# A change to a kernel

A Trainium2 kernel in raw Bass. Each change is traced through the code before it is run; then its result is given, and at the end why.

## The inputs

From the reference program:

~~~python
kernel_name = 'mk_hybrid_d1_jaxref_r8_8b4b0c'
~~~

The reference program's inputs, by name, type and shape:

~~~text
L0_attn_a_query: float32 [4, 512, 256]
L0_attn_a_key: float32 [2, 256, 256]
L0_attn_a_value: float32 [2, 256, 256]
L0_attn_a_Wqkv: float32 [768, 256]
L0_attn_a_Wproj: float32 [256, 256]
L0_attn_a_bproj: float32 [256]
L0_attn_b_Wq: float32 [256, 2048]
L0_attn_b_Wk: float32 [256, 2048]
L0_attn_b_Wv: float32 [256, 2048]
L0_attn_b_Wb: float32 [256, 16]
L0_attn_b_bb: float32 [16]
L0_attn_b_Wg: float32 [256, 2048]
L0_attn_b_Wo: float32 [2048, 256]
L0_attn_b_qconv_w: float32 [2048, 4]
L0_attn_b_qconv_b: float32 [2048]
L0_attn_b_kconv_w: float32 [2048, 4]
L0_attn_b_kconv_b: float32 [2048]
L0_attn_b_qn_w: float32 [128]
L0_attn_b_qn_b: float32 [128]
L0_attn_b_kn_w: float32 [128]
L0_attn_b_kn_b: float32 [128]
L0_ffn_w1: float32 [256, 256]
L0_ffn_w3: float32 [256, 256]
L0_ffn_w2: float32 [256, 256]
L0_ffn_wr: float32 [8, 256]
~~~

## The kernel

This version passes the check below. Parts that the changes do not touch are left out, as marked.

~~~python
# ... lines 1 to 5 stand in the diff
F32R = mybir.dt.float32r
ALU = mybir.AluOpType
ACT = mybir.ActivationFunctionType
AX = mybir.AxisListType
P = 128
EPS = 1e-5
NB, SEQ, D = 4, 512, 256
KD = D // P
NT = NB * SEQ // P
TPB = SEQ // P
NH, HN = 16, 16
SLOT = 32
HPG = P // HN
STACK = 3 * HN
# ... lines 20 to 29 stand in the diff
        return ctx.enter_context(nc.sbuf_tensor(f"ln_{name}_{tag}", shape, F32))
    stats = sb("stats", [P, tiles, 6])
    mean_var = sb("mean_var", [P, tiles, 2])
# ... lines 33 to 36 left out
    stats_done, aggregated, half_set, eps_added, rstd_ready, normed, transposed, hi_done, lo_done = (
        semaphore(f"ln_{s}_{tag}") for s in ("stats_done", "aggregated", "half_set", "eps_added", "rstd_ready",
                                             "normed", "transposed", "hi_done", "lo_done"))
    def statistics(dve, g):
        for n in range(g * group, (g + 1) * group):
            dve.bn_stats(stats[:, n, :], x_tok[:, n, :]).then_inc(stats_done, 1)
# ... lines 43 to 45 left out
    def constants(pool):
        pool.memset(minus_half[:], -0.5).then_inc(half_set, 1)
        pool.wait_ge(half_set, 1)
    def deviations(pool, g):
        c = slice(g * group, (g + 1) * group)
        pool.wait_ge(aggregated, (g + 1) * group)
        pool.tensor_scalar(var_eps[:, c], mean_var[:, c, 1], EPS, None, ALU.add).then_inc(eps_added, 1)
        pool.wait_ge(eps_added, g + 1)
        pool.tensor_tensor(rstd[:, c], var_eps[:, c], minus_half[:], ALU.pow).then_inc(rstd_ready, 1)
    def normalise(dve, g):
# ... lines 56 to 58 left out
        for t in range(group):
            n = g * group + t
            dve.tensor_scalar(xn[:, g % 2, t, :], x_tok[:, n, :], mean_var[:, n, 0:1], rstd[:, n:n + 1],
                              ALU.subtract, ALU.mult).then_inc(normed, 1)
    def transpose(pe, g):
        pe.wait_ge(normed, (g + 1) * group)
        if g >= turns:
            pe.wait_ge(lo_done, KD * (g - turns + 1))
# ... lines 67 to 71 left out
    def high_parts(act, g):
        act.wait_ge(transposed, g + 1)
        for k in range(KD):
            act.activation(xn_hi[:, k, g * cols:(g + 1) * cols], xt[g % turns][k][:], ACT.Copy).then_inc(hi_done, 1)
    def low_parts(dve, g):
        for k in range(KD):
            dve.wait_ge(hi_done, g * KD + k + 1)
# ... lines 79 to 86 stand in the diff
        xt = [[ctx.enter_context(nc.psum_tensor(f"ln_xt{i}{k}_a", [P, SEQ], F32)) for k in range(KD)]
              for i in range(2)]
        ln = layer_norm(nc, ctx, semaphore, "a", x_tok, ident, xn_hi, xn_lo, xt, NT, TPB)
        x_loaded = [semaphore(f"x_loaded{b}") for b in range(NB)]
        w_loaded, ident_zero, ident_ready, set_up, w_hi_ready, w_lo_ready = (semaphore(n) for n in (
            "w_loaded", "ident_zero", "ident_ready", "set_up", "w_hi_ready", "w_lo_ready"))
        block = ctx.enter_context(nc.Block())
        @block.sync
        def _(sp):
# ... lines 96 to 98 left out
            for dst, src in loads:
                sp.dma_start(dst, src).then_inc(w_loaded, 16)
            sp.wait_ge(w_loaded, 16 * len(loads))
        @block.gpsimd
        def _(pool):
            pool.memset(ident[:], 0.0).then_inc(ident_zero, 1)
# ... lines 105 to 117 left out
        def _(dve):
# ... lines 119 to 127 left out
            dve.wait_ge(w_hi_ready, 1)
            dve.tensor_tensor(w_lo[:], w_raw, f32(w_hi[:]), ALU.subtract).then_inc(w_lo_ready, 1)
# ... lines 130 to 136 left out
        def _(act):
            for g in range(NB):
                ln.high_parts(act, g)
                if g == 1:
                    act.wait_ge(w_loaded, 16 * len(loads))
                    act.activation(w_hi[:], w_raw, ACT.Copy).then_inc(w_hi_ready, 1)
def softmax_attention(nc, semaphore, w_hi, w_lo, k_stack, v_tok, bias_rows, x_tok, xn_hi, xn_lo, ident, ctx_tok):
# ... lines 144 to 149 left out
    with ExitStack() as ctx:
        def sb(name, shape, dt=F32):
            return ctx.enter_context(nc.sbuf_tensor(name, shape, dt))
        def psum(name, shape):
            return ctx.enter_context(nc.psum_tensor(name, shape, F32))
        def sem(name):
            return semaphore(name)
# ... lines 157 to 170 left out
        bias_added = sem("a_bias_added")
        proj_done = sem("a_proj_done")
        dense_hi_done = sem("a_dense_hi_done")
        dense_lo_done = sem("a_dense_lo_done")
        stacked = [[sem(f"a_stacked{i}{q}") for q in range(quads)] for i in range(2)]
        v_done = sem("a_v_done")
        v_copied = sem("a_v_copied")
        scores_done = sem("a_scores_done")
        max_done = sem("a_max_done")
        max_t_done = sem("a_max_t_done")
        max_hi_done = sem("a_max_hi_done")
        max_lo_done = sem("a_max_lo_done")
        max_rows = [sem(f"a_max_rows{q}") for q in range(quads)]
        scores_t_done = sem("a_scores_t_done")
        probs_done = sem("a_probs_done")
        pv_done = sem("a_pv_done")
        ctx_copied = sem("a_ctx_copied")
        ctx_t_done = sem("a_ctx_t_done")
        rden_done = sem("a_rden_done")
        ctx_done = sem("a_ctx_done")
        block = ctx.enter_context(nc.Block())
        @block.sync
        def _(sp):
            def stack(g, quad):
                i, hs = g % 2, slice(quad * 4, quad * 4 + 4)
                rows = slice(quad * 4 * HN, (quad + 1) * 4 * HN)
                sp.wait_ge(dense_hi_done, 2 * g + 2)
                sp.wait_ge(dense_lo_done, 2 * g + 2)
                if g >= 2:
                    sp.wait_ge(scores_t_done, 2 * ((g - 2) * chunks + (quad + 1) * TPB))
                for dst, w, parts in ((q_stack[i], 0, (dense_hi, dense_lo, dense_hi)),
                                      (k_stack[i], 1, (dense_hi, dense_hi, dense_lo))):
                    for r, src in enumerate(parts):
                        sp.dma_start(f32(dst[r * HN:(r + 1) * HN, hs, :]),
                                     f32(src[rows, i, w, :])).then_inc(stacked[i][quad], 16)
            def rows(g, quad):
                i, hs = g % 2, slice(quad * 4, quad * 4 + 4)
                for r, src, done in ((STACK, max_hi, max_hi_done), (STACK + 1, max_lo, max_lo_done)):
                    sp.wait_ge(done, quads * g + quad + 1)
                    sp.dma_start(f32(q_stack[i][r:r + 1, hs, :]), f32(src[:, quad, :])).then_inc(max_rows[quad], 16)
# ... lines 211 to 222 left out
        def _(pool):
            pool.tensor_tensor(x_tok[:], x_tok[:], bias_rows[:].unsqueeze(1).to_broadcast([P, NT, D]),
                               ALU.add).then_inc(bias_added, 1)
        @block.tensor
        def _(pe):
# ... lines 228 to 247 left out
            def transpose_max(g, quad):
                pe.wait_ge(max_done, g * tiles_per_group + (quad + 1) * tiles_per_quad)
                js = slice(quad * tiles_per_quad, (quad + 1) * tiles_per_quad)
                pe.transpose(misc[0:tiles_per_quad, 0:P], neg_max[:, g % 2, js], ident[:]).then_inc(max_t_done, 1)
# ... lines 252 to 404 left out
        def _(dve):
# ... lines 406 to 422 left out
            def normalise(q):
# ... lines 424 to 448 left out
def project_context(nc, semaphore, w, ctx_tok, ident, x_tok):
    with ExitStack() as ctx:
# ... lines 451 to 454 left out
        turned_done, copied_act, copied_dve, acc_done, added = (
            semaphore(s) for s in ("p_turned_done", "p_copied_act", "p_copied_dve", "p_acc_done", "p_added"))
# ... lines 457 to 485 left out
        def _(act):
            for b in range(NB):
# ... lines 488 to 490 left out
                act.activation(ctx_t[:, b % 2, 0, :], turned[b % 2][0][:], ACT.Copy).then_inc(copied_act, 1)
        @block.vector
        def _(dve):
            def copy(b):
                dve.wait_ge(turned_done, b + 1)
# ... lines 496 to 499 left out
            for b in range(NB):
                if b + 1 < NB:
                    copy(b + 1)
                for half in range(2):
# ... lines 504 to 506 left out
                    dve.tensor_tensor(x_tok[:, t:t + 2, :], acc[n % 4][:], x_tok[:, t:t + 2, :],
                                      ALU.add).then_inc(added, 1)
def norm_and_ffn(nc, semaphore, tag, weights, xn_hi, xn_lo, ident, x_tok, ahead=None):
    w_in_raw, w_in_hi, w_in_lo, w3, w2 = weights
    with ExitStack() as ctx:
        def sb(name, shape, dt=F32):
            return ctx.enter_context(nc.sbuf_tensor(f"f_{name}_{tag}", shape, dt))
        def psum(name, shape):
            return ctx.enter_context(nc.psum_tensor(f"f_{name}_{tag}", shape, F32))
        def sem(name):
            return semaphore(f"f_{name}_{tag}")
# ... lines 518 to 522 left out
        masked = sb("masked", [P, NT, NE])
# ... lines 524 to 542 left out
        ln = layer_norm(nc, ctx, semaphore, tag, x_tok, ident, xn_hi, xn_lo, xt, NT, TPB)
# ... lines 544 to 546 left out
        (rank_set, w_hi_ready, w_lo_ready, router_done, router_read, logits_done, route,
         gap_ready, ratio_ready, gates_ready, up_done, up_read, mid_done, mid_read, acc_done,
         summed_ready, tail_done, tail_read, rows_done, rows_added) = (sem(n) for n in names)
# ... lines 550 to 564 left out
        def _(pe):
            def router(g):
                tok, j = slice(g * SEQ, (g + 1) * SEQ), 0
                pe.wait_ge(ln.lo_done, KD * (g + 1))
# ... lines 569 to 603 left out
            pe.wait_ge(w_hi_ready, 1)
            pe.wait_ge(w_lo_ready, 1)
# ... lines 606 to 636 left out
        def _(act):
            act.activation(w_in_hi[:], w_in_raw[:], ACT.Copy).then_inc(w_hi_ready, 1)
            ln.high_parts(act, 0)
            def copy_logits(g):
# ... lines 641 to 643 left out
                act.activation(logit_rows[:, g % 2, :], rows[:], ACT.Copy).then_inc(router_read, 1)
# ... lines 645 to 663 left out
        def _(dve):
            dve.wait_ge(w_hi_ready, 1)
            dve.tensor_tensor(w_in_lo[:], w_in_raw[:], f32(w_in_hi[:]), ALU.subtract).then_inc(w_lo_ready, 1)
# ... lines 667 to 678 left out
            step = 1
            wide = [P, NT, NE]
            for pick in range(2):
                src = logits if pick == 0 else masked
                dve.wait_ge(route, step)
                dve.tensor_reduce(top[:, pick, :], src[:], AX.X, ALU.max).then_inc(route, 1)
                dve.wait_ge(route, step + 1)
                dve.tensor_tensor(same[:], src[:], top[:, pick, :].unsqueeze(2).to_broadcast(wide),
                                  ALU.is_equal).then_inc(route, 1)
                dve.wait_ge(route, step + 2)
                dve.tensor_tensor(ranked[:], same[:], rank[:].unsqueeze(1).to_broadcast(wide),
                                  ALU.mult).then_inc(route, 1)
                dve.wait_ge(route, step + 3)
                dve.tensor_reduce(first[:, pick, :], ranked[:], AX.X, ALU.max).then_inc(route, 1)
                dve.wait_ge(route, step + 4)
# ... lines 694 to 696 left out
                if pick == 0:
                    dve.wait_ge(route, step)
                    dve.scalar_tensor_tensor(masked[:], chosen[:, 0, :, :], -3.0e38, logits[:],
                                             ALU.mult, ALU.add).then_inc(route, 1)
                    step += 1
            dve.wait_ge(route, step)
            dve.tensor_tensor(gap[:], top[:, 1, :], top[:, 0, :], ALU.subtract).then_inc(gap_ready, 1)
            dve.wait_ge(ratio_ready, 1)
            dve.tensor_scalar(total[:], ratio[:], 1.0, None, ALU.add).then_inc(route, 1)
            dve.wait_ge(route, step + 1)
            dve.reciprocal(weight[:, 0, :], total[:]).then_inc(route, 1)
            dve.wait_ge(route, step + 2)
            dve.tensor_tensor(weight[:, 1, :], ratio[:], weight[:, 0, :], ALU.mult).then_inc(route, 1)
            dve.wait_ge(route, step + 3)
            for pick in range(2):
                dve.tensor_tensor(gates[:, pick, :, :], chosen[:, pick, :, :],
                                  weight[:, pick, :].unsqueeze(2).to_broadcast(wide), ALU.mult).then_inc(route, 1)
            dve.wait_ge(route, step + 5)
            dve.tensor_tensor(gates[:, 2, :, :], gates[:, 0, :, :], gates[:, 1, :, :], ALU.add).then_inc(gates_ready, 1)
# ... lines 716 to 720 left out
            dve.tensor_tensor(x_tok[0:NE, 0, :], rows[:, 0:D], x_tok[0:NE, 0, :], ALU.add).then_inc(rows_added, 1)
def norm_and_decay(nc, semaphore, w_beta, bias, xn_hi, xn_lo, ident, x_tok, beta_tok, keep_rows):
    with ExitStack() as ctx:
        def sb(name, shape, dt=F32):
            return ctx.enter_context(nc.sbuf_tensor(f"d_{name}", shape, dt))
        def sem(name):
            return semaphore(f"d_{name}")
# ... lines 728 to 740 stand in the diff
        @block.sync
        def _(sp):
            for i, b in enumerate(order):
                sp.wait_ge(keep_done, i + 1)
                sp.dma_start(keep_rows[:, b, :], keep[:, b, :]).then_inc(written, 16)
# ... lines 746 to 751 stand in the diff
        def _(pe):
            def turn(i):
                pe.wait_ge(beta_done, i + 1)
                b = order[i]
                for t in range(TPB):
                    last = pe.transpose(turned[:, b * TPB + t, :], beta_rows[:, b, t * P:(t + 1) * P],
                                        ident[0:LH, 0:LH])
                last.then_inc(turned_done, 1)
            pe.wait_ge(w_hi_ready, 1)
            pe.wait_ge(w_lo_ready, 1)
            for i, b in enumerate(order):
                if b == 0:
                    pe.wait_ge(ln.lo_done, KD)
# ... lines 765 to 769 left out
                last.then_inc(z_done, 1)
# ... lines 771 to 776 left out
        def _(act):
            act.activation(w_hi[:], w_beta[:], ACT.Copy).then_inc(w_hi_ready, 1)
            for i, b in enumerate(order):
                act.wait_ge(z_done, i + 1)
                act.activation(beta_rows[:, b, :], z[b][:], ACT.Sigmoid, bias=bias[:]).then_inc(beta_done, 1)
                if i == 0:
                    ln.high_parts(act, 0)
        @block.vector
        def _(dve):
            dve.wait_ge(w_hi_ready, 1)
            dve.tensor_tensor(w_lo[:], w_beta[:], f32(w_hi[:]), ALU.subtract).then_inc(w_lo_ready, 1)
            ln.statistics(dve, 0)
            ln.normalise(dve, 0)
# ... lines 790 to 796 stand in the diff
    pool.tensor_scalar(w_hi[:, :, part, :], w_raw[:, :, part, :], 1.0, 0.0, ALU.mult, ALU.add).then_inc(hi_done, 1)
    pool.wait_ge(hi_done, count)
    pool.tensor_tensor(w_lo[:, :, part, :], w_raw[:, :, part, :], f32(w_hi[:, :, part, :]),
                       ALU.subtract).then_inc(ready, 1)
def first_head_weights(semaphore, w_raw, w_hi, w_lo, w_heads, others):
    loaded, constants_loaded, hi_done, ready = (semaphore(n) for n in (
        "first_loaded", "first_constants_loaded", "first_hi_done", "first_ready"))
    def load(sp):
        sp.dma_start(w_raw[:], w_heads[0]).then_inc(loaded, 16)
        for dst, src in others:
            sp.dma_start(dst, src).then_inc(constants_loaded, 16)
        sp.wait_ge(constants_loaded, 16 * len(others))
    def split(pool):
        pool.wait_ge(loaded, 16)
# ... lines 811 to 824 stand in the diff
        def psum(name, shape=(P, SEQ)):
            return ctx.enter_context(nc.psum_tensor(f"l_{name}", list(shape), F32))
        def sem(name):
            return semaphore(f"l_{name}")
        Q, K, G, V = range(4)
        w_raw, w_hi, w_lo = head_weights
# ... lines 831 to 837 stand in the diff
        scale = sb("scale", [P, 2, 2 * TPB])
# ... lines 839 to 844 stand in the diff
        values = sb("values", [P, 4, TPB, PAIR])
        gated = sb("gated", [P, 4, SEQ])
        proj_q, proj_k, proj_gv, turn_q, turn_k, score_a, score_b, outp = (psum(n) for n in (
            "proj_q", "proj_k", "proj_gv", "turn_q", "turn_k", "score_a", "score_b", "outp"))
        proj = (proj_q, proj_k)
        turn = (turn_q, turn_k)
        w_loaded, consts_set, w_hi_done, w_ready = (sem(n) for n in (
            "w_loaded", "consts_set", "w_hi_done", "w_ready"))
        keep_loaded = [sem(f"keep_loaded{i}") for i in range(4)]
        q_proj, k_proj, g_proj, v_proj = (sem(n) for n in ("q_proj", "k_proj", "g_proj", "v_proj"))
        q_tap, k_tap, q_step, k_step, q_conv, k_conv = (sem(n) for n in (
            "q_tap", "k_tap", "q_step", "k_step", "q_conv", "k_conv"))
        q_act, k_act, gate_act = (sem(n) for n in ("q_act", "k_act", "gate_act"))
# ... lines 858 to 865 stand in the diff
            (q_proj, k_proj), (q_tap, k_tap), (q_step, k_step), (q_conv, k_conv), (q_act, k_act))
        block = ctx.enter_context(nc.Block())
        def wait(eng, semaphore, count):
            if not isinstance(count, int) or count > 0:
                eng.wait_ge(semaphore, count)
        def wait_apart(eng, semaphore, count):
            wait(eng, semaphore, count)
            eng.nop(nofuse=True)
        def has(u, lag):
            return not isinstance(u, int) or 0 <= u - lag < UNITS
        def steps(eng, step, lags):
            for k in range(BODY):
                step(0, k, k)
            with eng.Fori(1, PAIRS) as pair:
                for k in range(BODY):
                    step(pair, k, pair * BODY + k)
            for k in range(lags):
                step(PAIRS, k, UNITS + k)
        @block.sync
# ... lines 885 to 893 stand in the diff
                    if not (isinstance(nxt, int) and nxt >= PAIRS):
                        sp.dma_start(w_raw[:], w_heads[bass.ds(nxt, 1)]).then_inc(w_loaded, 16)
            for k in range(BODY):
                step(0, k, k)
            with sp.Fori(1, PAIRS - 1) as pair:
                for k in range(BODY):
                    step(pair, k, pair * BODY + k)
# ... lines 901 to 903 left out
        def _(pool):
# ... lines 905 to 907 left out
            pool.tensor_copy(diag[:, 0:P], ident[:]).then_inc(consts_set, 1)
            def split_weights(pair, part):
                if part == Q:
                    wait(pool, w_loaded, 16 * pair)
                wait_apart(pool, (q_proj, k_proj, g_proj, v_proj)[part], BODY * pair)
                split_head_weights(pool, w_raw, w_hi, w_lo, part, w_hi_done, 4 * (pair - 1) + part + 1, w_ready)
            def scales(v, k, w):
# ... lines 915 to 917 left out
                wait(pool, norm_done[w], v - 1)
                pool.tensor_tensor(small[:, 1, tiles], st[:, :, 1], st[:, :, 4], ALU.subtract)
                pool.tensor_tensor(small[:, 2, tiles], st[:, :, 2], st[:, :, 5], ALU.add).then_inc(stat_step[w], 1)
# ... lines 921 to 923 left out
                pool.tensor_scalar(small[:, 4, tiles], small[:, 2, tiles], 1.0 / DK, EPS, ALU.mult,
                                   ALU.add).then_inc(stat_step[w], 1)
                wait(pool, stat_step[w], 4 * v + 2)
                pool.tensor_tensor(small[:, 6, tiles], small[:, 3, tiles], quarter[:, tiles],
                                   ALU.mult).then_inc(stat_step[w], 1)
                pool.tensor_scalar(small[:, 5, tiles], small[:, 0, tiles], -0.5, 0.0, ALU.mult, ALU.add)
                wait(pool, stat_step[w], 4 * v + 3)
                pool.tensor_tensor(small[:, 7, tiles], small[:, 6, tiles], small[:, 4, tiles],
                                   ALU.add).then_inc(stat_step[w], 1)
                wait(pool, stat_step[w], 4 * v + 4)
                pool.tensor_tensor(scale[:, i, tiles], small[:, 7, tiles], minus_half[:, tiles],
                                   ALU.pow).then_inc(scales_ready[w], 1)
# ... lines 936 to 946 stand in the diff
                    nxt = pair + 1
                    for part in (Q, K, G):
                        split_weights(nxt, part)
            for k in range(BODY):
                step(0, k, k)
            with pool.Fori(1, PAIRS - 1) as pair:
                for k in range(BODY):
                    step(pair, k, pair * BODY + k)
            for k in range(BODY):
# ... lines 956 to 965 stand in the diff
                b, e = k // 2, k % 2
                tok, ch, j = slice(b * SEQ, (b + 1) * SEQ), slice(e * DK, (e + 1) * DK), 0
                for kd in range(KD):
                    for lhs, rhs in split_passes(w_hi[:, kd, part, ch], w_lo[:, kd, part, ch],
                                                 xn_hi[:, kd, tok], xn_lo[:, kd, tok]):
# ... lines 971 to 973 left out
            def project_values(k):
                b, half = k // 2, k % 2
                for t in range(2):
                    n = b * TPB + half * 2 + t
                    tok, j = slice(n * P, (n + 1) * P), 0
                    for kd in range(KD):
                        for lhs, rhs in split_passes(xn_hi[:, kd, tok], xn_lo[:, kd, tok],
                                                     w_hi[:, kd, V, :], w_lo[:, kd, V, :]):
                            last = pe.matmul(proj_gv[:, t * PAIR:(t + 1) * PAIR], lhs, rhs,
                                             start=(j == 0), stop=(j == 3 * KD - 1))
                            j += 1
# ... lines 985 to 991 stand in the diff
                for t in range(TPB):
                    last = pe.transpose(turn[w][:, t * P:(t + 1) * P], conv[:, w, k % 2, t * P:(t + 1) * P], ident[:])
                last.then_inc(turned[w], 1)
            def turn_back(v, w):
                wait(pe, norm_done[w], v + 1)
                for t in range(TPB):
                    last = pe.transpose(turn[w][:, t * P:(t + 1) * P], normed[:, w, t, :], ident[:])
                last.then_inc(returned[w], 1)
            def step(pair, k, u):
                if has(u, 1):
                    for w in range(2):
                        turn_tokens(u - 1, (k - 1) % BODY, w)
                if has(u, 2):
# ... lines 1005 to 1024 stand in the diff
                    wait(pe, values_done, u)
                    project(proj_gv, G, k).then_inc(g_proj, 1)
                if has(u, 1):
                    turn_back(u - 1, 0)
# ... lines 1029 to 1049 stand in the diff
                    wait(pe, gated_done, min(v + 2, UNITS) if isinstance(v, int) else v + 2)
                    wait(pe, added, v)
                    head = 2 * (pair if k >= 4 else pair - 1)
                    for t in range(2):
                        for e in range(2):
                            tok = slice((half * 2 + t) * P, (half * 2 + t + 1) * P)
                            last = pe.matmul(outp[:, t * D:(t + 1) * D], gated[:, (2 * w + e) % 4, tok],
# ... lines 1057 to 1062 left out
        def _(act):
            def tap(pair, k, u, w):
# ... lines 1065 to 1067 left out
                act.activation(conv[:, w, m, :], proj[w][:], ACT.Copy,
                               scale=par[:, h, (w + 1) * TAPS - 1:(w + 1) * TAPS]).then_inc(tap_sem[w], 1)
            def silu(pair, k, u, w):
                h, m = 2 * pair + k % 2, k % 2
                wait_apart(act, conv_sem[w], u + 1)
                act.activation(conv[:, w, m, :], conv[:, w, m, :], ACT.Silu,
                               bias=par[:, h, 2 * TAPS + w:2 * TAPS + w + 1]).then_inc(act_sem[w], 1)
            def normalise(v, k, w):
# ... lines 1076 to 1081 stand in the diff
                                          scale=scale[:, m, j:j + 1], bias=shift[:, m, j:j + 1])
                last.then_inc(norm_done[w], 1)
# ... lines 1084 to 1090 stand in the diff
                before = (u - 1, (k - 1) % BODY)
                if has(u, 0):
# ... lines 1093 to 1098 stand in the diff
                    normalise(*before, 1)
                if has(u, 0):
                    wait(act, g_proj, u + 1)
# ... lines 1102 to 1104 left out
                if has(u, 1):
                    norm_affine(*before, 0)
                if has(u, 0):
# ... lines 1108 to 1114 stand in the diff
                h, m = 2 * pair + k % 2, k % 2
                if s == 1:
                    wait(dve, tap_sem[w], u + 1)
# ... lines 1118 to 1120 left out
                ins = dve.scalar_tensor_tensor(conv[:, w, m, s:], proj[w][:, 0:SEQ - s], par[:, h, tap:tap + 1],
                                               conv[:, w, m, s:], ALU.mult, ALU.add)
                ins.then_inc(conv_sem[w] if s == TAPS - 1 else step_sem[w], 1)
            def mask(score, v, k, at, n):
# ... lines 1125 to 1131 stand in the diff
                if has(u, 1):
                    v, m = u - 1, (k - 1) % 2
                    for w in range(2):
# ... lines 1135 to 1139 left out
                if has(u, 2):
                    v = u - 2
                    wait(dve, decay_done, v + 1)
                    wait(dve, read_out, v - 1)
# ... lines 1144 to 1157 stand in the diff
                    convolve(pair, k, u, 1, 2)
                if has(u, 1):
# ... lines 1160 to 1166 stand in the diff
                if has(u, 3):
                    v, r = u - 3, (k - 3) % 4
                    wait(dve, read_out, v + 1)
                    wait(dve, gate_act, v + 1)
                    wait(dve, out_done, v - 2 - (k - 3) % 2)
                    dve.tensor_tensor(gated[:, r, :], outp[:], gate[:, r, :], ALU.mult).then_inc(gated_done, 1)
                if has(u, 1):
                    scan((k - 1) % 4, [1, 2, 3]).then_inc(decay_done, 1)
                if has(u, 0):
# ... lines 1176 to 1178 left out
                    wait(dve, read_out, u - half - 6)
                    dve.tensor_tensor(
# ... lines 1181 to 1183 left out
                        ALU.mult).then_inc(values_done, 1)
                if has(u, 4):
                    v, kk = u - 4, (k - 4) % BODY
# ... lines 1187 to 1189 left out
                    dve.tensor_tensor(x_tok[:, n:n + 2, :], outp[:].rearrange("p (t d) -> p t d", t=2),
                                      x_tok[:, n:n + 2, :], ALU.add).then_inc(added, 1)
            dve.wait_ge(consts_set, 4)
            steps(dve, step, 5)
def store(nc, semaphore, x_tok, out):
    with ExitStack() as ctx:
        stored = semaphore("stored")
        block = ctx.enter_context(nc.Block())
        @block.sync
# ... lines 1199 to 1206 stand in the diff
        return held[-1]
    with ExitStack() as ctx:
        def sb(name, shape, dt=F32, scope=ctx):
            return scope.enter_context(nc.sbuf_tensor(name, shape, dt))
        x_tok = sb("x_tok", [P, NT, D])
        ident = sb("ident", [P, P])
        xn_hi = sb("xn_hi", [P, KD, NB * SEQ], F32R)
        xn_lo = sb("xn_lo", [P, KD, NB * SEQ], F32R)
# ... lines 1215 to 1219 left out
        with ExitStack() as first:
# ... lines 1221 to 1223 left out
            with ExitStack() as attn:
# ... lines 1225 to 1232 left out
                load_and_norm(nc, semaphore, loads, x, ident, x_tok, xn_hi, xn_lo, qkv, k_stack, v_tok)
                softmax_attention(nc, semaphore, qkv[1], qkv[2], k_stack, v_tok, bias_rows, x_tok, xn_hi, xn_lo,
                                  ident, ctx_tok)
            project_context(nc, semaphore, proj_w, ctx_tok, ident, x_tok)
        with ExitStack() as second:
            head_weights = (sb("head_raw", [P, KD, 4, 2 * DK], scope=second),
# ... lines 1239 to 1255 stand in the diff
def kernel(**inputs):
    import numpy as np
    import concourse.bacc as bacc
    from concourse.bass_utils import run_bass_kernel_spmd
    def by_channel(a):
        return np.ascontiguousarray(a.reshape(-1, P, a.shape[-1]).transpose(1, 0, 2))
# ... lines 1262 to 1268 left out
    arrays = {
# ... lines 1270 to 1274 left out
        "w_mid": by_channel(a["L0_ffn_w3"].T),
        "w_out": by_channel(a["L0_ffn_w2"].T),
        "w_beta": by_channel(a["L0_attn_b_Wb"]),
        "b_beta": a["L0_attn_b_bb"][:, None],
        "w_heads": heads.transpose(2, 1, 0, 3, 4),
        "w_o": by_channel(a["L0_attn_b_Wo"]),
# ... lines 1281 to 1286 stand in the diff
            for n, v in arrays.items()}
    out = nc.dram_tensor("out", (NB, SEQ, D), F32, kind="ExternalOutput").ap()
    build(nc, out=out, **args)
    return run_bass_kernel_spmd(nc, [arrays], core_ids=[0]).results[0]["out"]
~~~

## The check

Each version is built for the chip and then run in the instruction-level simulator with its race detector on. The run must end, and the outputs must be finite and agree with the reference within bounds. A version can fail by a data race, a semaphore race, a deadlock, NaN or inf, wrong values, a read of memory that it has not written, or a refusal by the build. The simulator fills memory that was never written with NaN and refuses most reads of bytes that still belong to an earlier tile.

## Change 1, to the kernel above

~~~diff
--- before.py
+++ after.py
@@ -1,5 +1,4 @@
 from contextlib import ExitStack
-from types import SimpleNamespace
 import concourse.bass as bass
 from concourse import mybir
 F32 = mybir.dt.float32
@@ -20,10 +19,13 @@
 SOFT_SCALE = float(HN) ** -0.5
 NE = 8
 LH, DK, TAPS = 16, 128, 4
+HALF = SEQ // 2
 def f32(ap):
     return ap.bitcast(F32)
 def split_passes(hi_a, lo_a, hi_b, lo_b):
     return ((hi_a, hi_b), (hi_a, lo_b), (lo_a, hi_b))
+class Steps:
+    pass
 def layer_norm(nc, ctx, semaphore, tag, x_tok, ident, xn_hi, xn_lo, xt, tiles, group):
     cols, turns = group * P, len(xt)
     def sb(name, shape):
@@ -79,8 +81,10 @@
             c = slice(g * cols, (g + 1) * cols)
             dve.tensor_tensor(xn_lo[:, k, c], xt[g % turns][k][:], f32(xn_hi[:, k, c]),
                               ALU.subtract).then_inc(lo_done, 1)
-    return SimpleNamespace(statistics=statistics, constants=constants, deviations=deviations, normalise=normalise,
-                           transpose=transpose, high_parts=high_parts, low_parts=low_parts, lo_done=lo_done)
+    steps = Steps()
+    steps.statistics, steps.normalise, steps.low_parts, steps.lo_done = statistics, normalise, low_parts, lo_done
+    steps.constants, steps.deviations, steps.transpose, steps.high_parts = constants, deviations, transpose, high_parts
+    return steps
 def load_and_norm(nc, semaphore, loads, x, ident, x_tok, xn_hi, xn_lo, qkv, k_stack, v_tok):
     w_raw, w_hi, w_lo = qkv
     with ExitStack() as ctx:
@@ -728,13 +732,14 @@
         w_hi = sb("w_hi", [P, KD, LH], F32R)
         w_lo = sb("w_lo", [P, KD, LH], F32R)
         beta_rows = sb("beta_rows", [LH, NB, SEQ])
-        keep = sb("keep", [LH, NB, SEQ])
+        keep = sb("keep", [LH, NB, SEQ + HALF])
+        zeros = sb("zeros", [LH, HALF])
         z = [ctx.enter_context(nc.psum_tensor(f"d_z{b}", [LH, SEQ], F32)) for b in range(NB)]
         turned = ctx.enter_context(nc.psum_tensor("d_turned", [P, NT, LH], F32))
         xt = [[ctx.enter_context(nc.psum_tensor(f"d_xt{k}", [P, P], F32)) for k in range(KD)]]
         ln = layer_norm(nc, ctx, semaphore, "c", x_tok, ident, xn_hi, xn_lo, xt, 1, 1)
-        w_hi_ready, w_lo_ready, z_done, beta_done, keep_done, turned_done, copied, written = (
-            sem(n) for n in ("w_hi_ready", "w_lo_ready", "z_done", "beta_done", "keep_done", "turned_done",
+        zeros_set, w_hi_ready, w_lo_ready, z_done, beta_done, kept, keep_done, turned_done, copied, written = (
+            sem(n) for n in ("zeros_set", "w_hi_ready", "w_lo_ready", "z_done", "beta_done", "kept", "keep_done", "turned_done",
                              "copied", "written"))
         block = ctx.enter_context(nc.Block())
         order = list(range(1, NB)) + [0]
@@ -746,6 +751,7 @@
             sp.wait_ge(written, 16 * NB)
         @block.gpsimd
         def _(pool):
+            pool.memset(zeros[:], 0.0).then_inc(zeros_set, 1)
             ln.constants(pool)
             ln.deviations(pool, 0)
         @block.tensor
@@ -790,7 +796,12 @@
             ln.low_parts(dve, 0)
             for i, b in enumerate(order):
                 dve.wait_ge(beta_done, i + 1)
-                dve.tensor_scalar(keep[:, b, :], beta_rows[:, b, :], -1.0, 1.0, ALU.mult, ALU.add).then_inc(keep_done, 1)
+                dve.tensor_scalar(keep[:, b, 0:SEQ], beta_rows[:, b, :], -1.0, 1.0, ALU.mult, ALU.add).then_inc(kept, 1)
+                dve.wait_ge(kept, i + 1)
+                if i == 0:
+                    dve.wait_ge(zeros_set, 1)
+                dve.tensor_tensor_scan(keep[:, b, SEQ:], keep[:, b, HALF:SEQ], zeros[:], 1.0, ALU.mult,
+                                       ALU.add).then_inc(keep_done, 1)
             dve.wait_ge(turned_done, NB)
             dve.tensor_copy(beta_tok[:], turned[:]).then_inc(copied, 1)
 def split_head_weights(pool, w_raw, w_hi, w_lo, part, hi_done, count, ready):
@@ -811,14 +822,17 @@
         for part in range(4):
             split_head_weights(pool, w_raw, w_hi, w_lo, part, hi_done, part + 1, ready)
         pool.wait_ge(ready, 4)
-    return SimpleNamespace(load=load, split=split)
-def linear_attention(nc, semaphore, head_weights, w_heads, wo, par, norm, xn_hi, xn_lo, ident, beta_tok, keep_rows, x_tok):
+    steps = Steps()
+    steps.load, steps.split = load, split
+    return steps
+def linear_attention(nc, semaphore, head_weights, w_heads, wo, par, norm, k_norm, xn_hi, xn_lo, ident, beta_tok, keep_rows, x_tok):
     PAIRS, BODY = LH // 2, 2 * NB
     UNITS = PAIRS * BODY
     PAIR = 2 * DK
-    WIDTH = [SEQ - i * P for i in range(TPB)]
-    START = [0, 512, 1024, 896]
+    WIDTH = [HALF - i * P % HALF for i in range(TPB)]
+    START = [0, 2 * HALF, HALF, 2 * HALF + P]
     CAUSAL = sum(WIDTH)
+    FIRST = HALF // P
     with ExitStack() as ctx:
         def sb(name, shape, dt=F32):
             return ctx.enter_context(nc.sbuf_tensor(f"l_{name}", shape, dt))
@@ -831,7 +845,7 @@
         minus_half = sb("minus_half", [P, 2 * TPB])
         quarter = sb("quarter", [P, 2 * TPB])
         diag = sb("diag", [P, SEQ])
-        keep = sb("keep", [P, 4, SEQ])
+        keep = sb("keep", [P, 4, SEQ + HALF])
         conv = sb("conv", [P, 2, 2, SEQ])
         stats = sb("stats", [P, 2, 2 * TPB, 6])
         small = sb("small", [P, 8, 2 * TPB])
@@ -839,6 +853,9 @@
         shift = sb("shift", [P, 2, 2 * TPB])
         normed = sb("normed", [P, 2, TPB, DK])
         qk = sb("qk", [P, 2, 2, SEQ])
+        k_tok = sb("k_tok", [P, 2, 3, FIRST, DK])
+        q_late = sb("q_late", [P, 4, HALF])
+        state = sb("state", [P, 2, DK])
         decay = sb("decay", [P, CAUSAL])
         masked = sb("masked", [P, 2, CAUSAL])
         gate = sb("gate", [P, 4, SEQ])
@@ -858,8 +875,10 @@
         turned, stats_done, stat_step, scales_ready, norm_done, returned, qk_ready = (
             (sem(f"{n}_q"), sem(f"{n}_k")) for n in (
                 "turned", "stats_done", "stat_step", "scales_ready", "norm_done", "returned", "qk_ready"))
-        score_a_done, score_b_done, score_c_done = (sem(n) for n in ("score_a_done", "score_b_done", "score_c_done"))
-        decay_done, masked_a, masked_b, masked_c = (sem(n) for n in ("decay_done", "masked_a", "masked_b", "masked_c"))
+        score_a_done, score_b_done = (sem(n) for n in ("score_a_done", "score_b_done"))
+        decay_done, masked_a, masked_b = (sem(n) for n in ("decay_done", "masked_a", "masked_b"))
+        k_scaled, k_shifted, k_decayed, q_decayed, state_done = (sem(n) for n in (
+            "k_scaled", "k_shifted", "k_decayed", "q_decayed", "state_done"))
         values_done, read_out, gated_done, out_done, added = (sem(n) for n in (
             "values_done", "read_out", "gated_done", "out_done", "added"))
         proj_sem, tap_sem, step_sem, conv_sem, act_sem = (
@@ -885,9 +904,10 @@
         def _(sp):
             def step(pair, k, u):
                 wait(sp, decay_done, u - 3)
+                wait(sp, q_decayed, u - 3)
                 b, e = k // 2, k % 2
                 row = keep_rows[bass.ds(2 * pair + e, 1), b, :]
-                sp.dma_start(keep[:, k % 4, :], row.to_broadcast([P, SEQ])).then_inc(keep_loaded[k % 4], 16)
+                sp.dma_start(keep[:, k % 4, :], row.to_broadcast([P, SEQ + HALF])).then_inc(keep_loaded[k % 4], 16)
                 if k == BODY - 1:
                     wait(sp, w_ready, 4 * pair)
                     nxt = pair + 1
@@ -936,11 +956,33 @@
                 wait(pool, scales_ready[w], 2 * v + 1)
                 pool.tensor_tensor(shift[:, i, tiles], small[:, 5, tiles], scale[:, i, tiles],
                                    ALU.mult).then_inc(scales_ready[w], 1)
+            def decayed(v, k):
+                m, r = k % 2, k % 4
+                wide = [P, FIRST, DK]
+                wait(pool, norm_done[1], v + 1)
+                wait(pool, score_b_done, v - 1)
+                pool.tensor_tensor(k_tok[:, m, 0], normed[:, 1, 0:FIRST, :],
+                                   k_norm[:, 0, :].unsqueeze(1).to_broadcast(wide), ALU.mult).then_inc(k_scaled, 1)
+                wait(pool, qk_ready[0], v + 1)
+                wait(pool, read_out, v - 3)
+                pool.tensor_tensor(q_late[:, r, :], qk[:, 0, m, HALF:], keep[:, r, SEQ:],
+                                   ALU.mult).then_inc(q_decayed, 1)
+                wait(pool, k_scaled, v + 1)
+                pool.tensor_tensor(k_tok[:, m, 1], k_tok[:, m, 0],
+                                   k_norm[:, 1, :].unsqueeze(1).to_broadcast(wide), ALU.add).then_inc(k_shifted, 1)
+                wait(pool, k_shifted, v + 1)
+                wait_apart(pool, decay_done, v + 1)
+                for i in range(FIRST):
+                    at = START[i] + WIDTH[i] - 1
+                    last = pool.tensor_scalar(k_tok[:, m, 2, i, :], k_tok[:, m, 1, i, :], decay[:, at:at + 1], None,
+                                              ALU.mult)
+                last.then_inc(k_decayed, 1)
             pool.wait_ge(consts_set, 4)
             def step(pair, k, u):
                 if has(u, 1):
                     for w in range(2):
                         scales(u - 1, (k - 1) % BODY, w)
+                    decayed(u - 1, (k - 1) % BODY)
                 if k == 0 and not isinstance(pair, int):
                     split_weights(pair, V)
                 if k == BODY - 1 and has(u, 0):
@@ -956,10 +998,12 @@
                 u = (PAIRS - 1) * BODY + k
                 for w in range(2):
                     scales(u - 1, (k - 1) % BODY, w)
+                decayed(u - 1, (k - 1) % BODY)
                 if k == 0:
                     split_weights(PAIRS - 1, V)
             for w in range(2):
                 scales(UNITS - 1, BODY - 1, w)
+            decayed(UNITS - 1, BODY - 1)
         @block.tensor
         def _(pe):
             def project(out, part, k):
@@ -985,7 +1029,7 @@
                 return last
             def score(out, at, i, par_):
                 return pe.matmul(out[:, at:at + WIDTH[i]], qk[:, 1, par_, i * P:(i + 1) * P],
-                                 qk[:, 0, par_, i * P:SEQ], start=True, stop=True)
+                                 qk[:, 0, par_, i * P:i * P + WIDTH[i]], start=True, stop=True)
             def turn_tokens(v, k, w):
                 wait(pe, act_sem[w], v + 1)
                 wait(pe, qk_ready[w], v)
@@ -1005,20 +1049,27 @@
                     v, m = u - 2, k % 2
                     for w in range(2):
                         wait(pe, qk_ready[w], v + 1)
-                    wait(pe, masked_c, v)
-                    score(score_a, 0, 0, m).then_inc(score_a_done, 1)
+                    wait(pe, masked_a, v)
+                    score(score_a, 0, 0, m)
+                    score(score_a, HALF, 2, m).then_inc(score_a_done, 1)
+                    wait(pe, masked_b, v)
+                    wait(pe, state_done, v)
                     score(score_b, 0, 1, m)
-                    score(score_b, WIDTH[1], 3, m).then_inc(score_b_done, 1)
+                    score(score_b, P, 3, m)
+                    wait(pe, k_decayed, v + 1)
+                    kk = (k - 2) % BODY
+                    wait(pe, values_done, v + 1 - kk % 2)
+                    for i in range(FIRST):
+                        last = pe.matmul(score_b[:, 2 * P:2 * P + DK], k_tok[:, m, 2, i, :],
+                                         values[:, kk // 2, i, kk % 2 * DK:(kk % 2 + 1) * DK],
+                                         start=(i == 0), stop=(i == FIRST - 1))
+                    last.then_inc(score_b_done, 1)
                 if has(u, 0):
                     for w in range(2):
                         if k == 0:
                             wait(pe, w_ready, 4 * (pair - 1) + w + 1)
                         wait(pe, conv_sem[w], u)
                         project(proj[w], w, k).then_inc(proj_sem[w], 1)
-                if has(u, 2):
-                    v, m = u - 2, k % 2
-                    wait(pe, masked_a, v + 1)
-                    score(score_a, 0, 2, m).then_inc(score_c_done, 1)
                 if has(u, 0):
                     if k == 0:
                         wait(pe, w_ready, 4 * (pair - 1) + G + 1)
@@ -1029,21 +1080,27 @@
                 if has(u, 3):
                     v, kk = u - 3, (k - 3) % BODY
                     m, e, c = kk % 2, kk % 2, kk // 2
-                    wait(pe, masked_c, v + 1)
+                    wait(pe, masked_b, v + 1)
+                    wait(pe, state_done, v + 1)
+                    wait(pe, q_decayed, v + 1)
                     wait(pe, values_done, v + 2 - kk % 2)
                     wait(pe, added, v - 1)
-                    for i in reversed(range(TPB)):
-                        last = pe.matmul(outp[:, i * P:SEQ], values[:, c, i, e * DK:(e + 1) * DK],
-                                         masked[:, m, START[i]:START[i] + WIDTH[i]],
-                                         start=(i == TPB - 1), stop=(i == 0), skip_group_check=True)
+                    for i in (3, 2, None, 1, 0):
+                        if i is None:
+                            pe.matmul(outp[:, HALF:SEQ], state[:, m, :], q_late[:, kk % 4, :], start=False, stop=False,
+                                      skip_group_check=True)
+                        else:
+                            last = pe.matmul(outp[:, i * P:i * P + WIDTH[i]], values[:, c, i, e * DK:(e + 1) * DK],
+                                             masked[:, m, START[i]:START[i] + WIDTH[i]],
+                                             start=(i == TPB - 1), stop=(i == 0), skip_group_check=True)
                     last.then_inc(read_out, 1)
-                if has(u, 1):
-                    turn_back(u - 1, 1)
                 if has(u, 0):
                     if k == 0:
                         wait(pe, w_ready, 4 * (pair - 1) + V + 1)
                     wait(pe, gate_act, u + 1)
                     project_values(k).then_inc(v_proj, 1)
+                if has(u, 1):
+                    turn_back(u - 1, 1)
                 if has(u, 4):
                     v, kk = u - 4, (k - 4) % BODY
                     w, half = kk // 2, kk % 2
@@ -1076,6 +1133,8 @@
                 m = k % 2
                 wait(act, scales_ready[w], 2 * v + 2)
                 wait(act, returned[w], v)
+                if w == 1:
+                    wait(act, k_scaled, v)
                 for t in range(TPB):
                     j = w * TPB + t
                     last = act.activation(normed[:, w, t, :], turn[w][:, t * P:(t + 1) * P], ACT.Identity,
@@ -1084,7 +1143,9 @@
             def norm_affine(v, k, w):
                 m = k % 2
                 wait(act, returned[w], v + 1)
-                wait(act, score_c_done, v - 1)
+                wait(act, score_b_done, v - 1)
+                if w == 0:
+                    wait(act, q_decayed, v - 1)
                 act.activation(qk[:, w, m, :], turn[w][:], ACT.Identity, scale=norm[:, 2 * w:2 * w + 1],
                                bias=norm[:, 2 * w + 1:2 * w + 2]).then_inc(qk_ready[w], 1)
             def step(pair, k, u):
@@ -1093,6 +1154,11 @@
                     tap(pair, k, u, 0)
                 if has(u, 1):
                     normalise(*before, 0)
+                if has(u, 2):
+                    v = u - 2
+                    wait(act, score_b_done, v + 1)
+                    wait(act, read_out, v - 1)
+                    act.activation(state[:, k % 2, :], score_b[:, 2 * P:2 * P + DK], ACT.Copy).then_inc(state_done, 1)
                 if has(u, 0):
                     tap(pair, k, u, 1)
                 if has(u, 1):
@@ -1108,7 +1174,7 @@
                     silu(pair, k, u, 1)
                 if has(u, 1):
                     norm_affine(*before, 1)
-            steps(act, step, 1)
+            steps(act, step, 2)
         @block.vector
         def _(dve):
             def convolve(pair, k, u, w, s):
@@ -1125,7 +1191,7 @@
                 return dve.tensor_tensor(masked[:, k % 2, at:at + n], score[:, 0:n], decay[:, at:at + n], ALU.mult)
             def scan(r, tiles):
                 for i in tiles:
-                    last = dve.tensor_tensor_scan(decay[:, START[i]:START[i] + WIDTH[i]], keep[:, r, i * P:SEQ],
+                    last = dve.tensor_tensor_scan(decay[:, START[i]:START[i] + WIDTH[i]], keep[:, r, i * P:i * P + WIDTH[i]],
                                                   diag[:, 0:WIDTH[i]], 0.0, ALU.mult, ALU.add)
                 return last
             def step(pair, k, u):
@@ -1144,14 +1210,9 @@
                     wait(dve, score_a_done, v + 1)
                     mask(score_a, v, k, 0, 512).then_inc(masked_a, 1)
                     wait(dve, score_b_done, v + 1)
-                    mask(score_b, v, k, 512, 512).then_inc(masked_b, 1)
+                    mask(score_b, v, k, SEQ, CAUSAL - SEQ).then_inc(masked_b, 1)
                 if has(u, 0):
                     convolve(pair, k, u, 0, 1)
-                if has(u, 2):
-                    v = u - 2
-                    wait(dve, score_c_done, v + 1)
-                    mask(score_a, v, k, 1024, CAUSAL - 1024).then_inc(masked_c, 1)
-                if has(u, 0):
                     convolve(pair, k, u, 0, 2)
                     convolve(pair, k, u, 1, 1)
                     convolve(pair, k, u, 0, 3)
@@ -1160,7 +1221,8 @@
                     v, kk = u - 1, (k - 1) % BODY
                     rounds = 2 * (pair if k >= 1 else pair - 1) + kk // 4 + 1
                     wait(dve, keep_loaded[kk % 4], 16 * rounds)
-                    wait(dve, masked_c, v)
+                    wait(dve, masked_b, v)
+                    wait(dve, k_decayed, v)
                     scan(kk % 4, [0])
                 if has(u, 0):
                     convolve(pair, k, u, 1, 3)
@@ -1199,8 +1261,8 @@
         def _(sp):
             sp.dma_start(out.rearrange("b (t p) d -> p (b t) d", p=P), x_tok[:]).then_inc(stored, 16)
             sp.wait_ge(stored, 16)
-def build(nc, x, w_qkv, w_proj, b_proj, w_in, w_mid, w_out, w_beta, b_beta, w_heads, w_o, params, norms, out, stage=9):
-    keep_rows = nc.dram_tensor("keep_rows", [LH, NB, SEQ], F32, kind="Internal").ap()
+def build(nc, x, w_qkv, w_proj, b_proj, w_in, w_mid, w_out, w_beta, b_beta, w_heads, w_o, params, norms, k_norms, out):
+    keep_rows = nc.dram_tensor("keep_rows", [LH, NB, SEQ + HALF], F32, kind="Internal").ap()
     held = []
     def semaphore(name):
         held.append(nc.alloc_semaphore(name))
@@ -1239,17 +1301,19 @@
                             sb("head_hi", [P, KD, 4, 2 * DK], F32R, second),
                             sb("head_lo", [P, KD, 4, 2 * DK], F32R, second))
             wo = sb("wo", [P, LH, D], scope=second)
+            k_norm = sb("k_norm", [P, 2, DK], scope=second)
             par = sb("par", [P, LH, 2 * (TAPS + 1)], scope=second)
             norm = sb("norm", [P, 4], scope=second)
             beta_tok = sb("beta_tok", [P, NT, LH], scope=second)
             ahead = first_head_weights(semaphore, *head_weights, w_heads,
-                                       ((par[:], params), (norm[:], norms), (wo[:], w_o)))
+                                       ((par[:], params), (norm[:], norms), (k_norm[:], k_norms.to_broadcast([P, 2, DK])),
+                                        (wo[:], w_o)))
             norm_and_ffn(nc, semaphore, "b", ffn, xn_hi, xn_lo, ident, x_tok, ahead)
             nc.clear_and_free_semaphores(held)
             nc.all_engine_barrier()
             held.clear()
             norm_and_decay(nc, semaphore, beta_w, beta_bias, xn_hi, xn_lo, ident, x_tok, beta_tok, keep_rows)
-            linear_attention(nc, semaphore, head_weights, w_heads, wo, par, norm, xn_hi, xn_lo, ident, beta_tok,
+            linear_attention(nc, semaphore, head_weights, w_heads, wo, par, norm, k_norm, xn_hi, xn_lo, ident, beta_tok,
                              keep_rows, x_tok)
         norm_and_ffn(nc, semaphore, "d", ffn, xn_hi, xn_lo, ident, x_tok)
         store(nc, semaphore, x_tok, out)
@@ -1281,6 +1345,7 @@
         "params": np.concatenate(taps + biases, axis=-1).transpose(1, 0, 2),
         "norms": np.stack([a[f"L0_attn_b_{n}"] for n in ("qn_w", "qn_b", "kn_w", "kn_b")], axis=1),
     }
+    arrays["k_norms"] = np.stack([a["L0_attn_b_kn_w"], a["L0_attn_b_kn_b"]])[None]
     arrays = {n: np.ascontiguousarray(v) for n, v in arrays.items()}
     nc = bacc.Bacc("TRN2", target_bir_lowering=False, num_devices=1)
     args = {n: nc.dram_tensor(n, v.shape, mybir.dt.from_np(v.dtype), kind="ExternalInput").ap()
~~~

### Trace

1. The diff in order.
 - `SimpleNamespace` becomes `Steps`. `HALF` = 256.
 - `norm_and_decay`: `keep` grows to 768 columns and `zeros` is added, with semaphores `zeros_set` and `kept`. A scan fills columns 512:768.
 - `linear_attention`: `WIDTH`, `START` and `CAUSAL` change. New buffers are `k_tok`, `q_late`, `state` and `k_norm`. `score_c_done` and `masked_c` go, and five semaphores come.
 - SP: the wider row DMA also waits on `q_decayed`.
 - Pool: `decayed` is added.
 - PE: `score_a` holds tiles 0 and 2. `score_b` holds tiles 1 and 3 plus a state product. The output order changes and `turn_back(.,1)` moves.
 - ACT: a state copy and extra waits, lag 2.
 - DVE: the third mask is dropped and the scans are narrowed.
 - `build`: `keep_rows` and `k_norms`; the `stage` argument goes.

2. Layout. `WIDTH` = [256, 128, 256, 128] and `START` = [0, 512, 256, 640], so `CAUSAL` = 768. Tiles occupy 0:256, 512:640, 256:512 and 640:768 with no overlap. The mask of `score_a` covers 0:512 and that of `score_b` covers 512:768, in tile order 1, 3. In `score_b` the masks use columns 0:256 and the state product 256:384. Each start clears bits only, and the two-matmul state group opens last, so no unfinished sum loses its bits.

3. Arithmetic. `decay[:, at]` with `at` = 255 and 639 is the product up to token 255 for tiles 0 and 1. The new `keep` tail is the running product from token 256, seeded 1.0 with zeros added. Their product joins the halves correctly. The output group runs 3, 2, state, 1, 0: tile 3 starts, tile 2 overwrites 256:384 and adds on 384:512, the state adds on 256:512, tile 1 writes 128:256, and tile 0 adds there and overwrites 0:128. Values agree.

4. `norm_and_decay`. The scan waits `kept` i+1 and `zeros_set` 1. SP waits `keep_done`, incremented by the scan, which follows the first write. Source and destination columns are disjoint. `k_norm` has a [1, 2, 128] source broadcast to 128 partitions, loaded under `constants_loaded`. The `len(others)` wait counts it. This closes.

5. Is there a wait cycle? For PE step u, `k_decayed` v+1 with v = u-2 needs Pool's `decayed(u-2)` in Pool step u-1. That needs `decay_done` u-1 from DVE step u-1. For u = 2 this is Pool step 1 and DVE step 1, neither of which needs PE step 2. For u = 20 the same gap holds. ACT's `state` in step u waits PE step u, whose turned tokens come from `silu` in ACT step u-1. The moved `turn_back(u-1, 1)` follows `gate_act` u+1, and the gate is issued on ACT before `norm_affine(.,1)`. At the tail, lag 2 lets ACT copy unit 63 at u = 65. No cycle appears.

6. Reuse of the new buffers.
 - `k_tok[:, m]`: `score_b_done` v-1 covers unit v-2, and PE had waited on its `k_decayed`.
 - `q_late`: `read_out` v-3 covers unit v-4.
 - `state`: `read_out` v-1 covers unit v-2.
 - `decay`: DVE waits `k_decayed` v before the next scan.
 - `normed[:, 1]`: ACT waits `k_scaled` v.
 - `values` tiles 0 and 1: the count v+1 for even units and v for odd is the half that wrote them.
 All close.

7. `keep`, overwrite side. SP waits `q_decayed` u-3, so unit u-4 has been read before its slot is refilled. This closes.

8. `keep`, arrival side. Pool reads `keep[:, r, SEQ:]` in `pool.tensor_tensor(q_late[:, r, :], qk[:, 0, m, HALF:], keep[:, r, SEQ:], ...)`. The writer is the DMA with `.then_inc(keep_loaded[k % 4], 16)`. Does Pool wait for it? Before the read `decayed` waits `norm_done[1]` v+1, `score_b_done` v-1, `qk_ready[0]` v+1 and `read_out` v-3. The wait on `decay_done` v+1 stands after the read, in front of the `tensor_scalar` loop. None of these is `keep_loaded`.

9. Does one of those waits carry the DMA's completion indirectly? The printed consumer of `keep_loaded` is DVE, in step v+1: `wait(dve, keep_loaded[kk % 4], 16 * rounds)`, in front of `scan(kk % 4, [0])`.
 - `norm_done[1]` of unit v descends from the statistics, issued at the head of DVE step v+1, before that wait.
 - `qk_ready[0]` of unit v comes from `norm_affine(*before, 0)` in ACT step v+1, after PE's `turn_back(u-1, 0)`. Its PE predecessors wait `values_done` u, from DVE step v, and `conv_sem` u, also step v.
 - ACT reaches it before `silu(.., 1)`, which is the one needing `convolve(.., 1, 3)` behind the `keep_loaded` wait. The convolution for `w` = 0 ends before that wait, so even a `silu` of `w` = 0 ahead of it carries nothing.
 - `score_b_done` v-1 and `read_out` v-3 concern older units.

10. With numbers, v = 0: SP issues the row into `keep[:, 0, :]`, and `keep_loaded[0]` goes to 16. DVE waits 16 in step 1. Pool in step 1 passes `norm_done[1]` 1 and `qk_ready[0]` 1, the other two counts being nonpositive, and reads columns 512:768. No edge leads from the DMA to this read. At v = 9, slot 1, the previous row there is unit 5's; SP waited for its consumers, yet Pool has no edge to unit 9's arrival either. The last unit, 63, is alike. The Trainium skill's DMA page says that only the full completion increment shows that data has landed; having had ample time is not an order. Left-out Pool lines 905-907, 915-917 and 921-923 print no such wait; the forecast rests on the printed ones.

11. `score_b` readers. DVE's `mask(score_b, v, k, SEQ, CAUSAL - SEQ)` and ACT's `act.activation(state[...], score_b[:, 2 * P:2 * P + DK], ...)` both wait `score_b_done` v+1 and have no edge between them. The columns are disjoint, 0:256 against 256:384, but the bank and all four quadrants are shared. The Trainium skill's PSUM page states that a ScalarE read beside a VectorE read of one bank and quadrant raises the collision, even at disjoint columns. For v = 0 one PE increment releases both. This is a second unordered pair, though whether the detector counts read against read is not settled here.

12. Space and operands. Growth per partition is keep 4096, `k_tok` 6144, `q_late` 4096, `state` 1024 and `k_norm` 1024, less 2048 for `decay` and 4096 for `masked`: 10240 bytes net. The total cannot be formed, as allocations are left out. Pool's operands are all SBUF; ACT and DVE take the PSUM ones. `tensor_scalar` with a [P, 1] scalar is legal.

13. Ranking. The `keep` read on Pool lacks an order against the DMA write, beginning with unit 0. The unordered ACT and DVE reads of the `score_b` bank point the same way. The arithmetic and the wait graph are sound, so wrong values or a hang are less likely. The forecast is that the race detector reports Pool's read of `keep` against the row DMA.

Verdict before the run: it fails with a data race (chance of passing: 13 in 100).

### Result

The version failed with a data race.

~~~text
RaceCondition: Single-core race (core 0)
READ(l_keep) without proper synchronization with prior op WRITE(l_keep) that updates l_keep_loaded0 to 16, but this READ only waited on l_keep_loaded0 >= 0 since its last clear or decrement (384 increments before that are not counted). The prior op is SDMA packets on HWDGE queue of SP (qSPDynamicHW) engines 0,1,2,3,4,5,6,7,8,9,10,11,12,13,14,15 (#149 on engine 0).
Prior Instruction I-4182 :  SP DMACopy out=[dt.float32@l_keep_set:[[3072, 128], [1, 768]]] in=[dt.float32@keep_rows_set:[[0, 128], [1, 768]]] queue=qSPDynamicHW mode=Copy oob_is_err=True cce_op=AluOpType.bypass single_packet=False ant_dge_precooked=True  update:S[l_keep_loaded0]+=16
Current Instruction I-4359 :  PL TensorTensor wait:S[l_qk_ready_q]>=1 out=[dt.float32@l_q_late_set:[[1024, 128], [1, 256]]] in=[dt.float32@l_qk_set+256:[[2048, 128], [1, 256]], dt.float32@l_keep_set+512:[[3072, 128], [1, 256]]] op=AluOpType.mult  update:S[l_q_decayed]++1
~~~

## Trying a fix

Steps 8 to 10 found it: I-4359 reads `l_keep` behind `l_qk_ready_q` only, and I-4182 writes it. DVE's `keep_loaded` wait precedes `decay_done`, so that existing Pool wait must precede the read. Step 11's `score_b` pair likewise needs ACT behind `masked_b`.

~~~diff
--- before.py
+++ after.py
@@ -966,4 +966,5 @@
                 wait(pool, qk_ready[0], v + 1)
                 wait(pool, read_out, v - 3)
+                wait_apart(pool, decay_done, v + 1)
                 pool.tensor_tensor(q_late[:, r, :], qk[:, 0, m, HALF:], keep[:, r, SEQ:],
                                    ALU.mult).then_inc(q_decayed, 1)
@@ -972,5 +973,4 @@
                                    k_norm[:, 1, :].unsqueeze(1).to_broadcast(wide), ALU.add).then_inc(k_shifted, 1)
                 wait(pool, k_shifted, v + 1)
-                wait_apart(pool, decay_done, v + 1)
                 for i in range(FIRST):
                     at = START[i] + WIDTH[i] - 1
@@ -1157,5 +1157,5 @@
                 if has(u, 2):
                     v = u - 2
-                    wait(act, score_b_done, v + 1)
+                    wait(act, masked_b, v + 1)
                     wait(act, read_out, v - 1)
                     act.activation(state[:, k % 2, :], score_b[:, 2 * P:2 * P + DK], ACT.Copy).then_inc(state_done, 1)
~~~

`decay_done` v+1 follows DVE's full `keep_loaded` count, so it orders the DMA before both Pool reads. `masked_b` v+1 follows `score_b_done` v+1 and separates the two PSUM reads. DVE reaches that mask before it needs the current ACT step, and `q_decayed` v+1 is first needed two PE steps later, so no wait cycle shows. Left-out waits and a fault hidden behind the first one remain the risks. Chance of passing: 80 in 100.

The patched version passed the check.

The run confirms that Pool's read of `keep` is now ordered; the patched version was not run on a chip. The patch cures the fault. The `masked_b` hunk was not tested alone. "behind `l_qk_ready_q` only" is false: `wait(pool, norm_done[1], v + 1)` precedes too. Of "both Pool reads", only the first is of `keep`; the other is of `decay`. "must precede the read" is too strong: a direct Pool wait for the full `keep_loaded` count would also order the read, without putting it behind DVE's scans.

## Why change 1 failed

The deciding rule comes from the message and the Trainium skill's DMA page: only the full completion increment shows that data has landed. In this kernel a reader is ordered by that count, or by a wait that descends from it. The earlier kernel read `keep` in `scan` alone, behind DVE's `wait(dve, keep_loaded[kk % 4], 16 * rounds)`. A chip could read stale or partly landed rows (not run).

The trace in hindsight. The forecast was right. Steps 8 to 10 decided it, and they hold. Steps 9 and 10 rested partly on left-out lines, and the message confirms that no wait on `keep_loaded` hid there. Step 12 recounts to 10240 bytes net. Step 11's second fault, the ACT and DVE reads of one `score_b` bank, is absent from the patched version, where ACT waits `masked_b` v+1. Whether the checker would report that pair stays open.

To carry over. When a change gives a DMA-filled buffer a reader on another engine, check that the new reader waits for the DMA's full count, or for something that descends from such a wait, before its first read and not after it.
